# A change to a kernel

A Trainium2 kernel in raw Bass. Each change is traced through the code before it is run; then its result is given, and at the end why.

## The inputs

The reference program's inputs, by name, type and shape:

~~~text
L0_attn_x: float32 [8, 512, 128]
L0_attn_wq_w: float32 [128, 128]
L0_attn_wq_b: float32 [128]
L0_attn_wk_w: float32 [128, 128]
L0_attn_wk_b: float32 [128]
L0_attn_wv_w: float32 [128, 128]
L0_attn_wv_b: float32 [128]
L0_ffn_w1_w: float32 [512, 128]
L0_ffn_w1_s: float32 [512]
L0_ffn_w2_w: float32 [512, 128]
L0_ffn_w2_s: float32 [512]
L0_ffn_h1_w: float32 [512, 512]
L0_ffn_h1_s: float32 [512]
L0_ffn_h2_w: float32 [512, 512]
L0_ffn_h2_s: float32 [512]
L0_ffn_w3_w: float32 [128, 512]
L0_ffn_w3_s: float32 [128]
L1_attn_Wq: float32 [128, 128]
L1_attn_Wk: float32 [128, 128]
L1_attn_Wv: float32 [128, 128]
L1_attn_Wo: float32 [128, 128]
L1_ffn_w_gate: float32 [352, 128]
L1_ffn_w_up: float32 [352, 128]
L1_ffn_w_down: float32 [128, 352]
L2_attn_norm_w: float32 [128]
L2_attn_Wq: float32 [128, 128]
L2_attn_bq: float32 [128]
L2_attn_Wk: float32 [128, 128]
L2_attn_bk: float32 [128]
L2_attn_Wv: float32 [128, 128]
L2_attn_bv: float32 [128]
L2_attn_Wo: float32 [128, 128]
L2_attn_bo: float32 [128]
L2_ffn_wqkv: float32 [2, 128, 1536]
L2_ffn_q_scale: float32 [2, 64]
L2_ffn_k_scale: float32 [2, 64]
L2_ffn_wo: float32 [2, 512, 128]
L2_ffn_ln_g: float32 [2, 128]
L2_ffn_ln_b: float32 [2, 128]
L2_ffn_w1: float32 [2, 128, 682]
L2_ffn_b1: float32 [2, 682]
L2_ffn_w2: float32 [2, 341, 128]
L2_ffn_b2: float32 [2, 128]
L3_attn_Wk: float32 [32, 128]
L3_attn_Wv: float32 [32, 128]
L3_attn_Wq: float32 [32, 128]
L3_attn_Wo: float32 [128, 32]
L3_attn_ckw: float32 [32, 4]
L3_attn_ckb: float32 [32]
L3_attn_cvw: float32 [32, 4]
L3_attn_cvb: float32 [32]
L3_attn_cqw: float32 [32, 4]
L3_attn_cqb: float32 [32]
L3_attn_mW1: float32 [32, 32]
L3_attn_mW2: float32 [32, 32]
L3_attn_aW: float32 [32, 128]
L3_attn_ab: float32 [32]
L3_attn_eW: float32 [32, 128]
L3_attn_eb: float32 [32]
L3_attn_tW: float32 [32, 128]
L3_attn_tb: float32 [32]
L3_attn_norm_g: float32 [128]
L3_attn_gW: float32 [128, 128]
L3_attn_gb: float32 [128]
L3_ffn_w12: float32 [8, 512, 128]
L3_ffn_w3: float32 [8, 128, 256]
L3_ffn_gate_w: float32 [8, 128]
~~~

## The kernel

This version passes the check below. Parts that the changes do not touch are left out, as marked.

~~~python
from contextlib import ExitStack
import numpy as np
import concourse.bass as bass
from concourse import mybir
F32 = mybir.dt.float32
BF16 = mybir.dt.bfloat16
U32 = mybir.dt.uint32
U16 = mybir.dt.uint16
ALU = mybir.AluOpType
ACT = mybir.ActivationFunctionType
AX = mybir.AxisListType
P = 128
BATCH, T, D = 8, 512, 128
NT = T // P
H, HD = 16, 8
NG = H // 4
EPS_LN, EPS_RMS = 1e-5, 1e-6
NEG = -1.0e30
HID0 = 512
I1, BLK = 352, 16
INNER, LH, LD, WIN, HID2 = 512, 8, 64, 64, 341
DM, CH = 32, 64
E3, H3 = 8, 256
BELOW = 1.0 - 2.0 ** -22
NOW = 3
# ... lines 26 to 31 stand in the diff
    def tick(self, ins):
        self.n += 1
        ins.then_inc(self.sem, 1)
    def wait(self):
        if self.n:
            self.eng.wait_ge(self.sem, self.n)
    def do(self, ins):
        self.tick(ins)
        self.wait()
class Kit:
# ... lines 42 to 57 left out
        self.saved, self.spread = self.rows[i][0], self.rows[i][1:]
    def clear_last(self, engine, rows=None, factor=False):
# ... lines 60 to 64 left out
        for sems in cleared:
            assert [s.num for s in sems] == list(range(sems[0].num, sems[0].num + len(sems)))
            engine.sem_clear(range(sems[0].num, sems[0].num + len(sems)))
NAMED = {}
def sbuf(nc, ctx, name, shape, dt=F32):
# ... lines 70 to 74 left out
    for _ in range(n):
        nc.tensor.matmul(K.ps[:, bank, :], K.identb[:, :], K.filler[:, :], start=True, stop=True)
def fp4_blocks(nc, ch, V, Q, a, acc, sc, rs, npart, n):
# ... lines 78 to 80 left out
    A = a[0:npart, 0:n]
# ... lines 82 to 91 left out
    upper = A.bitcast(U16).rearrange("p (n two) -> p n two", two=2)[:, :, 1]
# ... lines 93 to 96 left out
    ch.do(nc.vector.tensor_tensor(A, A, C, ALU.add))
    yield
    ch.do(nc.vector.tensor_tensor(A, A, C, ALU.subtract))
    yield
    ch.do(nc.vector.tensor_tensor(blocks(Q), blocks(A), spread(s), ALU.mult))
    yield
def quantize_weights(nc, K, w, q, scr, ch, quantized):
    values = w[:, :, :].rearrange("p c d -> p (c d)")
    yield from fp4_blocks(nc, ch, values, q[:, :, :].rearrange("p c d -> p (c d)"), *scr, P, 9 * D)
    nc.vector.engine_nop().then_inc(quantized, 1)
def weight_turns(K, q):
    turns = []
# ... lines 109 to 119 stand in the diff
    return (values, sbuf(nc, ctx, "fp4_steps", [P, n], BF16),
            sbuf(nc, ctx, "fp4_scale", [P, n // BLK]), sbuf(nc, ctx, "fp4_rscale", [P, n // BLK]))
def prepare(nc, K, layer, beside=None, then=None, save=None):
    (vec, var_ready, rstd_ready, xn_ready, turned, xnT_ready, xr_ready, xr_turned, xrT_ready, projected,
     first, left, parts_ready, shifted) = K.pool[38:52]
    v_used = K.pool[37]
    beside = beside or Beside().start(nc)
    rms = layer == 2
    if then:
        shift = copy_shifted(nc, K, turned, shifted, 6, NT)
        then = then(shifted)
    bq = K.b2_q[:, 0:1] if rms else None
    bk = K.b2_k[:, 0:1] if rms else None
    with ExitStack() as tmp:
        rest = sbuf(nc, tmp, "rest", [P, 2, T])
        parts = K.parts
        srcT = K.xrT if rms else sbuf(nc, tmp, "prep_xnT", [P, T])
        with nc.Block() as block:
            @block.sync
            def _(sp):
# ... lines 140 to 142 left out
                for m in range(2):
                    sp.wait_ge(parts_ready, m + 1)
                    sp.dma_start(K.parts_d[m].rearrange("i p t -> p i t"),
                                 parts[:, m, :, :]).then_inc(K.saved, 16)
# ... lines 147 to 210 left out
            def _(pe):
# ... lines 212 to 217 left out
                for t in range(NT):
                    pe.wait_ge(xn_ready, t + 1)
                    nc.tensor.transpose(K.ps[:, 6, t * P:(t + 1) * P], (K.y if rms else K.xn)[:, t, :],
                                        K.ident[:, :]).then_inc(turned, 1)
# ... lines 222 to 244 left out
            def _(act):
                if rms:
                    act.wait_ge(xr_turned, NT)
                    nc.scalar.activation(K.xrT[:, :], K.ps[:, 7, :], ACT.Identity,
                                         scale=K.rmsw_col[:, 0:1]).then_inc(xrT_ready, 1)
                    shift[0](act)
                else:
                    act.wait_ge(turned, NT)
                    nc.scalar.activation(srcT[:, :], K.ps[:, 6, :], ACT.Identity).then_inc(xnT_ready, 1)
# ... lines 254 to 259 left out
                for m in range(2):
                    act.wait_ge(left, m + 1)
                    nc.scalar.activation(parts[:, m, 1, :], rest[:, m, :], ACT.Identity).then_inc(first, 1)
# ... lines 263 to 266 left out
def spread_loads(nc, K, engine, queries=True, keys=True, groups=range(NG)):
    engine.wait_ge(K.saved, 32)
    for g in groups:
        heads = slice(4 * g, 4 * g + 4)
        part = lambda m: K.parts_d[m].rearrange("i (d h) t -> i d h t", d=HD)[:, :, heads, :]
        for i in range(3):
            rows = slice(24 * i, 24 * i + 24)
            if queries:
                engine.dma_start(K.qs[rows, heads, :],
                                 part(0)[i].unsqueeze(0).to_broadcast([3, HD, 4, T])).then_inc(K.spread[g], 16)
            if keys:
                engine.dma_start(K.ks[rows, heads, :], part(1)).then_inc(K.spread[g], 16)
# ... lines 279 to 298 left out
def attention(nc, K, causal, wo=None, bo=None, combine=True, beside=None, after_store=False,
# ... lines 300 to 304 left out
    if causal:
        items = [(0, (0, 1, 2, 3)), (1, (0, 1)), (1, (2, 3))] + [(t, (j,)) for t in (2, 3) for j in range(4)]
        by_step = (0, 1, 2, 3, 5, 6, 8, 9, 11)
    else:
        items = [(t, (j,)) for j in range(4) for t in range(NT)]
# ... lines 310 to 316 left out
    def at_step(s):
# ... lines 318 to 321 left out
        second = [2 * a, 2 * a + 1] if 0 <= a < 8 * NG else []
# ... lines 323 to 326 left out
    for s in range(STEPS):
        _, maxima, second, _, _ = at_step(s)
# ... lines 329 to 332 left out
    with ExitStack() as tmp:
# ... lines 334 to 338 left out
        with nc.Block() as block:
            @block.tensor
            def _(pe):
                def bank_read(*use):
                    if place[use] >= 3:
                        kind, n = uses[place[use] - 3]
                        pe.wait_ge(exped if kind == "second" else lo_ready, n + 1)
# ... lines 346 to 378 left out
                for s in range(STEPS):
                    first, maxima, second, weigh, back = at_step(s)
                    for g in maxima:
# ... lines 382 to 386 left out
                        mm.then_inc(turned, 1)
                    for g in back:
# ... lines 389 to 393 left out
                        if waits_first and second:
# ... lines 395 to 444 left out
            def _(act):
                for s in range(-beside.BEFORE, STEPS):
                    _, maxima, second, weigh, _ = at_step(s)
                    for g in maxima:
                        act.wait_ge(turned, g + 1)
                        if g >= 2:
                            act.wait_ge(rows, 32 * (g - 1))
                        nc.scalar.activation(mparts[:, g % 2, 0, :], K.ps[0:4, bank("maxima", g), :],
                                             ACT.Identity).then_inc(hi_ready, 1)
# ... lines 454 to 462 left out
                    for q in weigh:
                        g, k = divmod(q, NT)
                        if k == NT - 1:
# ... lines 466 to 468 left out
                            nc.scalar.activation(oT[:, g % 2, :], K.ps[:, 5, :], ACT.Identity).then_inc(oT_ready, 1)
                    beside.run(beside.on_scalar, s)
                beside.run(beside.on_scalar)
                if wo is not None:
                    act.wait_ge(att_turned, 1)
                    act.wait_ge(oturned, NG)
                    nc.scalar.activation(oT[:, 0, :], K.ps[:, 0, :], ACT.Identity).then_inc(attT_ready, 1)
# ... lines 476 to 559 left out
class TernaryFfn(Beside):
# ... lines 561 to 564 left out
        self.nc, self.K = nc, K
# ... lines 566 to 570 left out
        nc, K = self.nc, self.K
        for layer, (w, src) in enumerate(((K.w0_h1, self.h), (K.w0_h2, self.g))):
# ... lines 573 to 592 left out
        nc, K = self.nc, self.K
        for layer, (s, dst) in enumerate(((K.s0_h1, self.g), (K.s0_h2, self.h))):
# ... lines 595 to 603 left out
    def vector(self, dve):
        nc, K = self.nc, self.K
        yield self.OUT_STEP + NT
        dve.wait_ge(self.out_done, 1)
        nc.vector.tensor_tensor(K.g[:, :, :], K.ps[:, 6, :].rearrange("p (t d) -> p t d", t=NT),
                                K.s0_3[:, :].unsqueeze(1).to_broadcast([P, NT, D]), ALU.mult).then_inc(self.g_in, 1)
# ... lines 610 to 614 left out
class Fp4Ffn(Beside):
# ... lines 616 to 622 left out
        self.nc, self.K = nc, K
# ... lines 624 to 633 left out
    def tensor(self, pe):
        nc, K = self.nc, self.K
# ... lines 636 to 639 left out
        mm.then_inc(self.turned, 1)
# ... lines 641 to 671 left out
    def scalar(self, act):
        nc, K = self.nc, self.K
        yield self.XQ_STEP
        act.wait_ge(self.turned, 1)
        nc.scalar.activation(self.xqT[:, :], K.ps[:, 7, :], ACT.Identity).then_inc(self.xqT_ready, 1)
        for t in range(NT):
            yield self.UP_STEPS[t]
            act.wait_ge(self.projected, t + 1)
            nc.scalar.activation(self.h[:, t, :], K.ps[:, 6, 0:I1], ACT.Silu).then_inc(self.silu_done, 1)
        for c in range(3):
# ... lines 682 to 684 left out
            nc.scalar.activation(self.hT[0:n, c, :], K.ps[0:n, 6 + c % 2, :], ACT.Identity).then_inc(self.hT_ready, 1)
# ... lines 686 to 690 left out
        nc, K = self.nc, self.K
# ... lines 692 to 694 left out
        for _ in fp4_blocks(nc, ch, K.xn[:, :, :].rearrange("p t d -> p (t d)"),
                            self.xq[:, :, :].rearrange("p t d -> p (t d)"), *self.scr, P, NT * D):
# ... lines 697 to 708 left out
        for _ in fp4_blocks(nc, ch, flat, flat, *self.scr, P, NT * I1):
# ... lines 710 to 718 left out
        self.nc, self.K = nc, K
# ... lines 720 to 723 left out
        self.late = range(E3 - len(self.DOWN), E3)
# ... lines 725 to 731 left out
        nc, K = self.nc, self.K
# ... lines 733 to 771 left out
        nc, K = self.nc, self.K
# ... lines 773 to 779 left out
        nc, K = self.nc, self.K
# ... lines 781 to 814 left out
        nc, K = self.nc, self.K
# ... lines 816 to 826 left out
        self.nc, self.K = nc, K
# ... lines 828 to 830 left out
        self.late = range(E3 - len(self.DOWN), E3)
# ... lines 832 to 834 left out
        nc, K = self.nc, self.K
# ... lines 836 to 840 left out
        nc, K = self.nc, self.K
# ... lines 842 to 848 left out
class MiddleExpert(Beside):
    EXPERT = NOW
    UP, READ = ((1.5, 2.5), (7.5, 9.5)), (5, 11)
    PRODUCTS, DOWN, OUT = (5, 11), (14.5, 16.5, 18.5, 20.5), 23
    def __init__(self, nc, K, slots):
        self.nc, self.K = nc, K
# ... lines 855 to 857 left out
        nc, K = self.nc, self.K
# ... lines 859 to 876 left out
    def scalar(self, act):
        nc, K = self.nc, self.K
        for c in range(2):
            yield self.READ[c]
            if c == 0:
                act.wait_ge(K.saved, 32)
# ... lines 883 to 886 left out
            nc.scalar.activation(self.gate, K.ps[:, 6, :], ACT.Identity, scale=0.5).then_inc(self.read, 1)
            nc.scalar.activation(self.value, K.ps[:, 7, :], ACT.Identity).then_inc(self.read, 1)
# ... lines 889 to 893 left out
    def gpsimd(self, pool):
        nc, K = self.nc, self.K
# ... lines 896 to 908 left out
        pool.wait_ge(self.first_added, len(range(NOW + TAIL, E3)))
        y = K.y_experts[:, :, :].rearrange("p t d -> p (t d)")
        nc.gpsimd.tensor_tensor(y, y, self.gate, ALU.add).then_inc(self.used, 1)
class TailExpert(Beside):
    EXPERT = NOW + 1
    UP, HID = ((26.5, 27.5), (32.2, 33.5)), (34, 35.5)
    READ = 29, 35
# ... lines 916 to 918 left out
        self.nc, self.K = nc, K
# ... lines 920 to 923 left out
        nc, K = self.nc, self.K
# ... lines 925 to 942 left out
    def scalar(self, act):
        nc, K = self.nc, self.K
# ... lines 945 to 953 left out
        nc.scalar.activation(self.slots[1], y, ACT.Identity, scale=0.5).then_inc(self.y_halved, 1)
    def vector(self, dve):
        nc, K = self.nc, self.K
# ... lines 957 to 976 left out
        nc, K = self.nc, self.K
# ... lines 978 to 988 left out
    while any(d is not None for d in due):
# ... lines 990 to 1015 left out
def copy_shifted(nc, K, turned, shifted, bank, turns=1):
    def scalar(act):
        act.wait_ge(turned, turns)
        nc.scalar.activation(K.shT[0:64, :], K.ps[0:64, bank, :], ACT.Identity).then_inc(shifted, 1)
    def vector(dve):
        nc.vector.memset(K.shT[64:128, 0:1], 0.0)
        dve.wait_ge(turned, turns)
        nc.vector.tensor_copy(K.shT[64:128, 1:T], K.ps[64:128, bank, 0:T - 1]).then_inc(shifted, 1)
    return scalar, vector
def local_qkv(nc, K, ctx, shifted):
    (projected, squared, v_copied, summed, clipped, rn_ready, rotated, q_scaled, k_scaled,
     qk_turned, copied, vec, added, k_added) = K.pool[0:14]
# ... lines 1028 to 1036 left out
    def tensor(pe, banks_free):
# ... lines 1038 to 1047 left out
        def turn(t):
            for m in range(2):
                pe.wait_ge((q_scaled, k_scaled)[m], t + 1)
                if t:
                    pe.wait_ge(copied, 2 * t - 1 + m)
# ... lines 1053 to 1069 left out
    def scalar(act):
        def copy(t):
            act.wait_ge(qk_turned, 2 * t + 1)
            nc.scalar.activation(K.qT[:, :, t * P:(t + 1) * P],
                                 K.ps[:, 6, :].rearrange("p (h t) -> p h t", t=P),
                                 ACT.Identity).then_inc(copied, 1)
            act.wait_ge(qk_turned, 2 * t + 2)
            nc.scalar.activation(K.kT[:, :, t * P:(t + 1) * P],
                                 K.ps[:, 7, :].rearrange("p (h t) -> p h t", t=P),
                                 ACT.Identity).then_inc(copied, 1)
        for t in range(NT):
# ... lines 1081 to 1086 left out
            nc.scalar.activation(K.v_tm[t], K.ps[:, b + 2, :], ACT.Identity).then_inc(v_copied, 1)
# ... lines 1088 to 1093 left out
    def vector(dve):
        ch = Chain(dve, vec)
        for t in range(NT):
# ... lines 1097 to 1110 left out
            for m, (cos, sin) in enumerate(((K.cosq, K.sinq), (K.cosk, K.sink))):
                src = K.ps[:, b + m, :].rearrange("p (h two d) -> p h two d", two=2, d=LD // 2)
# ... lines 1113 to 1144 left out
def local_attention(nc, K, L):
# ... lines 1146 to 1149 left out
    with ExitStack() as tmp:
# ... lines 1151 to 1155 left out
        with nc.Block() as block:
# ... lines 1157 to 1164 left out
            def _(pe):
# ... lines 1166 to 1182 left out
                def turn(w):
# ... lines 1184 to 1188 left out
                    for e in range(2):
                        if w:
                            pe.wait_ge((copied, kept)[e], w)
# ... lines 1192 to 1198 left out
                        mm.then_inc(turned, 1)
                def weigh(p):
                    pe.wait_ge(copied, 2 * p + 2)
                    pe.wait_ge(kept, 2 * p + 2)
# ... lines 1203 to 1237 left out
            def _(dve):
# ... lines 1239 to 1252 left out
                def copy(w):
                    p, u = divmod(w, 2)
                    first, n = blocks(u)
                    dve.wait_ge(turned, 2 * w + 1)
                    if p >= 2 and u == 0:
                        dve.wait_ge(weighed, p - 1)
                    nc.vector.tensor_copy(pT[:, p % 2, 0, first * P:(first + n) * P],
                                          K.ps[:, 4, 0:n * P]).then_inc(copied, 1)
# ... lines 1261 to 1278 left out
            def _(act):
                def exps(w):
                    u = w % 2
                    act.wait_ge(lowered, w + 1)
                    if w >= RING:
                        act.wait_ge(turned, 2 * (w - RING + 1))
# ... lines 1285 to 1290 left out
                def copy(w):
                    p, u = divmod(w, 2)
                    first, n = blocks(u)
                    act.wait_ge(turned, 2 * w + 2)
                    if p >= 2 and u == 0:
                        act.wait_ge(weighed, p - 1)
                    nc.scalar.activation(pT[:, p % 2, 1, first * P:(first + n) * P], K.ps[:, 5, 0:n * P],
                                         ACT.Identity).then_inc(kept, 1)
                def output(p):
                    act.wait_ge(weighed, p + 1)
                    nc.scalar.activation(K.oT[:, p, :], K.ps[:, 6, :], ACT.Identity).then_inc(oT_ready, 1)
# ... lines 1302 to 1322 left out
class Glu(Beside):
# ... lines 1324 to 1327 left out
        self.nc, self.K, self.L = nc, K, L
# ... lines 1329 to 1339 left out
    def tensor(self, pe):
        nc, K, L = self.nc, self.K, self.L
# ... lines 1342 to 1355 left out
        mm.then_inc(self.turned, 1)
# ... lines 1357 to 1379 left out
        nc, K, L = self.nc, self.K, self.L
# ... lines 1381 to 1411 left out
        nc, K = self.nc, self.K
# ... lines 1413 to 1416 left out
    def scalar(self, act):
        nc, K, L = self.nc, self.K, self.L
        self.shift_act(act)
        yield self.TURN_STEP
        act.wait_ge(self.turned, 1)
        nc.scalar.activation(self.hnT[:, :], K.ps[:, self.turn_bank, :], ACT.Identity, scale=K.ln2_g[L][:, 0:1],
                             bias=K.ln2_b[L][:, 0:1]).then_inc(self.hnT_ready, 1)
        for c in range(3):
# ... lines 1425 to 1429 left out
            nc.scalar.activation(self.gl[0:n, c % 2, :], K.ps[0:n, self.up_banks[c % len(self.up_banks)][1], :],
                                 ACT.Gelu, bias=K.b2_up[L][0:n, 3 + c:4 + c]).then_inc(self.gelu_done, 1)
class GluThenQkv(Glu):
# ... lines 1433 to 1455 left out
    def tensor(self, pe):
        yield from super().tensor(pe)
        nc, K = self.nc, self.K
# ... lines 1459 to 1464 left out
        for step, t, i in self.steps(0, 5, 7, 8):
            yield step
            b, tile = self.BANKS[t], slice(t * P, (t + 1) * P)
            if i == 0:
# ... lines 1469 to 1472 left out
                else:
                    pe.wait_ge(self.copied, 2 * [u for u in range(t) if self.BANKS[u] == b][-1] + 2)
# ... lines 1475 to 1497 left out
        pe.wait_ge(self.copied, 2 * max(t for t in range(NT) if self.BANKS[t] == (0, 1)) + 2)
    def scalar(self, act):
        yield from super().scalar(act)
        nc, K = self.nc, self.K
        yield self.Y_STEP
        self.shift2[0](act)
        for step, t, i in self.steps(1, 6, 8, 9):
# ... lines 1505 to 1512 left out
            elif i == 6:
                act.wait_ge(self.v_done, t + 1)
                nc.scalar.activation(K.late_v[t], K.ps[:, b[0], :], ACT.Identity).then_inc(self.v_copied, 1)
            else:
                m = i - 8
                act.wait_ge(self.qk_turned, 2 * t + m + 1)
                nc.scalar.activation((K.late_qT, K.late_kT)[m][:, :, tile],
                                     K.ps[:, b[1 - m], :].rearrange("p (h t) -> p h t", t=P),
                                     ACT.Identity).then_inc(self.copied, 1)
    def vector(self, dve):
        yield from super().vector(dve)
        nc, K = self.nc, self.K
# ... lines 1525 to 1528 left out
        for step, t, i in self.steps(2, 3, 4, 5, 6):
# ... lines 1530 to 1558 left out
            else:
# ... lines 1560 to 1569 left out
                src = K.ps[:, b[m], :].rearrange("p (h two d) -> p h two d", two=2, d=LD // 2)
# ... lines 1571 to 1581 left out
        nc, K = self.nc, self.K
# ... lines 1583 to 1607 left out
def normalise_next(nc, K, dve, normed=None):
    vec, var_ready, rstd_ready = K.pool[64:67]
# ... lines 1610 to 1624 left out
    _, var_ready, rstd_ready = K.pool[64:67]
    pool.wait_ge(var_ready, 1)
    nc.gpsimd.tensor_tensor(K.rstd[:, 0:NT], K.var[:, 0:NT], K.neghalf[:, 0:NT], ALU.pow).then_inc(rstd_ready, 1)
class NextQkv(Beside):
    TURN, PROJECT, ADD, ROTATE, SUM, TURN_BACK, FIRST = 1, 3, (4, 5, 7, 8), 9, 11, 15, 15
    REST, SECOND, THIRD, GATES, GATED = 15, (17, 18), (19, 21), (20, 21, 26, 27), (22, 23, 27, 28)
    def __init__(self, nc, K, ctx, gate_landed=None, part=None):
        self.nc, self.K, self.gate_landed = nc, K, gate_landed
# ... lines 1633 to 1638 left out
        self.rest = sbuf(nc, ctx, "rest", [P, 2, T])
        self.a = sbuf(nc, ctx, "silu_a", [P, 2, T])
        self.warm = sbuf(nc, ctx, "warm", [P, 1])
    def tensor(self, pe):
        nc, K = self.nc, self.K
# ... lines 1644 to 1646 left out
        mm.then_inc(self.turned, 1)
# ... lines 1648 to 1671 left out
    def scalar(self, act):
        nc, K = self.nc, self.K
        yield self.TURN
        act.wait_ge(self.turned, 1)
        nc.scalar.activation(self.xnT[:, :], K.ps[:, 4, :], ACT.Identity).then_inc(self.xnT_ready, 1)
        yield self.FIRST
        nc.scalar.activation(self.warm[:, :], K.neghalf[:, 0:1], ACT.Silu)
        for m in range(2):
            act.wait_ge(self.qk_turned, m + 1)
            nc.scalar.activation(K.parts[:, m, 0, :], K.ps[:, 4 + m, :], ACT.Identity).then_inc(self.first, 1)
        for m in range(2):
            yield self.SECOND[m]
            act.wait_ge(self.left, m + 1)
            nc.scalar.activation(K.parts[:, m, 1, :], self.rest[:, m, :], ACT.Identity).then_inc(self.first, 1)
# ... lines 1686 to 1693 left out
        nc, K = self.nc, self.K
# ... lines 1695 to 1734 left out
    def store_parts(self, sp):
        for m in range(2):
            sp.wait_ge(self.parts_ready, m + 1)
            sp.dma_start(self.K.parts_d[m].rearrange("i p t -> p i t"),
                         self.K.parts[:, m, :, :]).then_inc(self.K.saved, 16)
# ... lines 1740 to 1746 left out
class GatedNorm(Beside):
    GATE, NORM = 20, 24
    def __init__(self, nc, K, glu):
        self.nc, self.K, self.glu = nc, K, glu
        self.silu_done, self.vec, self.var_ready, self.rstd_ready, self.xn_ready, self.turned, self.evac = K.pool[0:7]
    def tensor(self, pe):
        nc, K = self.nc, self.K
# ... lines 1754 to 1758 left out
        mm.then_inc(self.turned, 1)
    def scalar(self, act):
        nc, K = self.nc, self.K
# ... lines 1762 to 1765 left out
        act.wait_ge(self.turned, 1)
        nc.scalar.activation(K.xnT[:, :], K.ps[:, 7, :], ACT.Identity).then_inc(self.evac, 1)
    def vector(self, dve):
        nc, K = self.nc, self.K
# ... lines 1770 to 1787 left out
        nc, K = self.nc, self.K
# ... lines 1789 to 1792 left out
def last_feed_forward(nc, K, ctx):
    gate_landed, reloaded = K.pool[51:53]
    with ExitStack() as tmp:
# ... lines 1796 to 1799 left out
        with nc.Block() as block:
# ... lines 1801 to 1827 left out
            def _(sp):
                K.clear_last(sp)
                for i, (dst, src) in enumerate(K.w0_loads):
                    sp.dma_start(dst, src).then_inc(gate_landed if i < 2 else reloaded, 16)
# ... lines 1832 to 1836 left out
def experts(nc, K, b):
# ... lines 1838 to 1841 left out
    with ExitStack() as tmp:
# ... lines 1843 to 1859 left out
        with nc.Block() as block:
# ... lines 1861 to 1895 left out
            def _(act):
                for n in range(2 * NOW):
# ... lines 1898 to 1905 left out
                    if n == 1:
                        act.wait_ge(projected, 1)
                        nc.scalar.activation(raw[:, 3:T + 3], K.ps[0:96, 4, :], ACT.Identity).then_inc(raw_ready, 1)
# ... lines 1909 to 1922 left out
            def _(dve):
                ch = Chain(dve, vec)
                nc.vector.memset(raw[:, 0:3], 0.0).then_inc(raw_ready, 1)
                nc.vector.tensor_scalar(bias[:, :], K.b3_aet[0:64, 0:1], 0.5, None, ALU.mult).then_inc(halved, 1)
# ... lines 1927 to 2038 left out
def masks():
# ... lines 2040 to 2043 left out
    band0 = np.where(c < WIN, NEG, band).astype(np.float32)
    return np.concatenate([np.eye(P, dtype=np.float32), mq, mq.T, band0, band, band], axis=1)
def build_kernel(nc, A, out):
    NAMED.clear()
    with ExitStack() as ctx:
        K = Kit(nc, ctx)
        K.ps = ctx.enter_context(nc.psum_tensor("banks", [P, 8, 512], F32))
        K.x_d = nc.dram_tensor("x_scratch", [BATCH, T, D], F32, kind="Internal").ap()
        K.fac_d = nc.dram_tensor("factor_scratch", [BATCH + 1, T, D], F32, kind="Internal").ap()
        K.parts_d = nc.dram_tensor("parts_scratch", [2, 3, H * HD, T], BF16, kind="Internal").ap()
        K.kvq_d = nc.dram_tensor("kvq_scratch", [BATCH, 96, T], F32, kind="Internal").ap()
        K.aet_d = nc.dram_tensor("aet_scratch", [BATCH, 96, T], F32, kind="Internal").ap()
        def sb(name, shape, dt=F32, c=ctx):
            return sbuf(nc, c, name, shape, dt)
        K.ident = sb("ident", [P, P])
        K.neghalf = sb("neghalf", [P, 2 * NT * LH])
        K.stats = sb("stats", [P, NT, 6])
# ... lines 2061 to 2068 stand in the diff
            batch_loop(nc, K, loop, A, out)
        with ExitStack() as mem:
            memory(nc, K, mem, A, out)
def batch_loop(nc, K, ctx, A, out):
    def sb(name, shape, dt=F32):
        return sbuf(nc, ctx, name, shape, dt)
    def x_tiles(b):
        return A["x"][b, :, :].rearrange("(t p) d -> p t d", p=P)
    shown, projects, gates, tables, first, soon, late = [], [], [], [], [], [], []
    def whole(name, src=None, bc=False, loads=late):
        src = A[name] if src is None else src
        shape = ([P] + list(src.shape)) if bc else list(src.shape)
        t = sb(name + "_s", shape)
        ap = src.partition_broadcast(P) if bc else src
        full = tuple(slice(None) for _ in shape)
        loads.append((t[full], ap[full] if not bc else ap))
        return t
    K.w0_qkv = whole("w0_qkv", loads=projects)
    K.b0_qkv = whole("b0_qkv", bc=True, loads=projects)
    shared = sb("shared", [P, 11 * T])
    K.w0_h1, K.w0_h2 = [shared[:, 4 * T * i:4 * T * (i + 1)].rearrange("p (k n) -> p k n", n=T) for i in range(2)]
    K.w0_1, K.w0_2 = shared[:, 8 * T:9 * T], shared[:, 9 * T:10 * T]
    K.w0_3 = shared[:, 10 * T:11 * T].rearrange("p (k n) -> p k n", n=D)
    K.w0_loads = [(K.w0_1, A["w0_1"][:, :]), (K.w0_2, A["w0_2"][:, :])] + [
        (t, A[n][:, :, :]) for t, n in ((K.w0_h1, "w0_h1"), (K.w0_h2, "w0_h2"), (K.w0_3, "w0_3"))]
    gates.extend(K.w0_loads[0:2])
    soon.extend(K.w0_loads[2:])
    K.late_qT, K.late_kT = K.w0_h1, K.w0_h2
    late_v = [shared[:, (8 + t) * T:(9 + t) * T] for t in range(NT - 1)]
# ... lines 2098 to 2138 stand in the diff
    K.v32 = sb("v32", [P, NT, H, 32])
    K.late_v = late_v + [K.xnT[:, :]]
    K.identb = sb("identb", [P, P], BF16)
    K.filler = sb("filler", [P, T], BF16)
    K.mask_q = sb("mask_q", [P, P], BF16)
    K.mask_k = sb("mask_k", [P, P], BF16)
    K.mask_bands = sb("mask_bands", [P, 3, P + WIN], BF16)
    K.region = sb("region", [P, 4, T])
    K.qs, K.ks = sb("qs", [P, H, T], BF16), sb("ks", [P, H, T], BF16)
    K.qT, K.kT, K.v_tm = K.late_qT, K.late_kT, K.late_v
    K.oT = K.region
    with ExitStack() as tmp:
        K.xr = sbuf(nc, tmp, "xr", [P, NT, D])
        K.parts = sbuf(nc, tmp, "parts", [P, 2, 3, T], BF16)
        consts = masks()
        ct = sbuf(nc, tmp, "consts", [P, consts.shape[1]])
# ... lines 2155 to 2158 left out
        sines = scr[0][:, 0:NT * 2 * D].rearrange("p (t d) -> p t d", t=NT)
        pads = [w4[96:P, 2, :], w4[96:P, 5, :], w4[:, 8, 96:P]]
        shown.append((K.xn[:, :, :], x_tiles(0)))
        projects.insert(0, (K.ident[:, :], nc.inline_tensor(np.eye(P, dtype=np.float32), name="ident_c").ap()))
        tables.append((tabs[:, :, :, :], nc.inline_tensor(xpos_tables(), name="xpos_c").ap()))
        tables.append((qks[:, :, :, :], A["qk_scales"].partition_broadcast(P)))
        tables.append((ct[:, :], nc.inline_tensor(consts, name="masks_c").ap()))
        for c, n in ((0, "w_gate"), (3, "w_up")):
# ... lines 2167 to 2176 stand in the diff
                engine.dma_start(dst, src).then_inc(landed, 16)
        with nc.Block() as block:
            @block.sync
            def _(sp):
                fetch(sp, shown, shown_in)
                fetch(sp, projects[2::2], projects_in)
                fetch(sp, gates[1:], gates_in)
                fetch(sp, tables[1:], tables_in)
# ... lines 2185 to 2191 stand in the diff
            def _(act):
                fetch(act, projects[0:1], projects_in)
                fetch(act, projects[1::2], projects_in)
                fetch(act, gates[0:1], gates_in)
                fetch(act, tables[0:1], tables_in)
                nxt.run(nxt.on_scalar, nxt.TURN)
                fetch(act, first[1::2], first_in)
# ... lines 2199 to 2206 stand in the diff
                nc.gpsimd.memset(K.neghalf[:, :], -0.5).then_inc(half_set, 1)
                ch.do(nc.gpsimd.memset(K.v32[:, :, :, :], 0.0))
                nc.gpsimd.memset(K.v32[:, :, :, HD:HD + 1], 1.0).then_inc(v_set, 1)
                pool.wait_ge(half_set, 1)
                next_power(nc, K, pool)
                pool.wait_ge(K.pool[66], 1)
                nc.gpsimd.memset(K.filler[:, :], 1.0)
# ... lines 2214 to 2225 stand in the diff
                normalise_next(nc, K, dve, nxt.normed)
                dve.wait_ge(tables_in, 16 * len(tables))
                for L in range(2):
                    for m, t in enumerate((K.cosq[L], K.sinq[L], K.cosk[L], K.sink[L])):
                        nc.vector.tensor_tensor(t[:, :, :], tabs[:, m, :, :],
                                                qks[:, L, m, :].unsqueeze(1).to_broadcast([P, NT, LD]), ALU.mult)
                o = 0
                for t in (K.identb[:, :], K.mask_q[:, :], K.mask_k[:, :], *[K.mask_bands[:, i, :] for i in range(3)]):
                    n = t.shape[1]
                    nc.vector.tensor_copy(t, ct[:, o:o + n])
                    o += n
                dve.wait_ge(projects_in, 16 * len(projects))
                dve.wait_ge(v_set, 1)
                nxt.run(nxt.on_vector, nxt.THIRD[1])
                dve.wait_ge(first_in, 16 * len(first))
                steps = quantize_weights(nc, K, w4, q4, scr, ch, quantized)
                for gate in nxt.GATED:
                    next(steps)
# ... lines 2244 to 2252 stand in the diff
                pe.wait_ge(nxt.normed, NT)
# ... lines 2254 to 2260 stand in the diff
        with ExitStack() as tmp:
            attention(nc, K, False, beside=TernaryFfn(nc, K, tmp), after_store=True, fetched=True, x_in=K.xn)
        with ExitStack() as prep:
            K.parts = sbuf(nc, prep, "parts", [P, 2, 3, T], BF16)
            probs = sbuf(nc, prep, "early", [P, 12, T])
            ffn = Fp4ThenExperts(nc, K, prep, probs).start(nc)
            K.use_rows(1)
            prepare(nc, K, 1, beside=ffn)
            attention(nc, K, True, K.w1_o, beside=ffn, waits_first=10, probs=probs)
# ... lines 2270 to 2289 left out
def memory(nc, K, ctx, A, out):
    def sb(name, shape, dt=F32):
        return sbuf(nc, ctx, name, shape, dt)
    G, J, R = 2, 4, 4
# ... lines 2294 to 2302 left out
        sb(n, [P, G, T]) for n in ("om_s", "et_s", "E_all", "impulse", "A_all", "B_all")]
# ... lines 2304 to 2306 left out
    W, S, Wd, Sd, WS = [sb(n, [P, 2, G, 32]) for n in ("W", "S", "W_decayed", "S_decayed", "S_share")]
# ... lines 2308 to 2311 left out
    sg_f, sg_t, sg_r, h_t, dp_f, z_sq, hr, hra, hrb, ds, dst = [
        sb(n, [P, P]) for n in ("sg_f", "sg_t", "sg_r", "h_tok", "dp", "dz_sq", "hr", "hr_a", "hr_b",
                                "ds", "ds_part")]
# ... lines 2315 to 2346 left out
    bank = lambda use: RING[use % len(RING)]
# ... lines 2348 to 2363 left out
    with nc.Block() as block:
        @block.sync
        def _(sp):
            drained(sp)
            sp.dma_start(mean_w[:, :, :], nc.inline_tensor(mean, name="mean_c").ap()).then_inc(mean_in, 16)
            for b in (0, 4, 1, 5, 2, 6, 3, 7):
                sp.dma_start(aet[0:96, b, :], K.aet_d[b, :, :]).then_inc(aet_in[b % 4], 16)
                if b == 4:
                    for dst_, src in consts:
                        sp.dma_start(dst_, src).then_inc(const_in, 16)
            for m, dst_ in enumerate((k_in, v_in, q_f)):
                src = K.kvq_d[:, 32 * m:32 * m + 32, :].rearrange("(g j) p t -> j p g t", j=J)
                for j in range(J):
                    sp.dma_start(dst_[32 * j:32 * j + 32, :, :], src[j]).then_inc(q_in if m == 2 else kvq_in, 16)
# ... lines 2378 to 2383 left out
            for j in range(J):
                sp.dma_start(wo[32 * j:32 * j + 32, j, :], A["w3_o"]).then_inc(wo_in, 16)
# ... lines 2386 to 2397 left out
        def _(act):
# ... lines 2399 to 2413 left out
            def tokens(dst_, turned, use, n):
                act.wait_ge(turned, n + 1)
                src = K.ps[:, bank(use + n), :].rearrange("p (c d) -> p c d", d=P)
                nc.scalar.activation(dst_[:, 4 * n:4 * n + 4, :], src, ACT.Identity).then_inc(t_copied, 1)
                if dst_ is k_t:
                    nc.scalar.activation(ksq[:, 4 * n:4 * n + 4, :], src, ACT.Square).then_inc(k_squared, 1)
# ... lines 2420 to 2432 left out
            def keep(c):
                act.wait_ge(r_done, c + 1)
                nc.scalar.activation(at(ret, c), K.ps[:, 5:7, 0:CH], ACT.Identity).then_inc(kept, 1)
# ... lines 2436 to 2448 left out
            def spread_retrieved(c):
# ... lines 2450 to 2454 left out
                for j in range(J):
                    q = slice(32 * j, 32 * j + 32)
                    nc.scalar.activation(hr_bd[q, :, j, :], g2(hr[:, :])[q, :, :], ACT.Identity).then_inc(hbd_done, 1)
            for c in range(NCH):
# ... lines 2459 to 2464 left out
                if c:
                    act.wait_ge(w2_turned, c)
                    for j in range(J):
                        q = slice(32 * j, 32 * j + 32)
                        nc.scalar.activation(W2_bd[q, 0, :, q], W2[q, :, :], ACT.Identity).then_inc(w3_done, 1)
# ... lines 2470 to 2479 left out
                if c:
                    act.wait_ge(s_done, c)
                    for j in range(J):
                        q = slice(32 * j, 32 * j + 32)
                        nc.scalar.activation(S_bd[q, c % R, :, :, q].rearrange("p m g d -> p (m g) d"),
                                             S[q, :, :, :].rearrange("p m g d -> p (m g) d"), ACT.Identity).then_inc(s_bd, 1)
# ... lines 2486 to 2507 left out
        def _(pe):
# ... lines 2509 to 2594 left out
            def first_retrieval(c):
# ... lines 2596 to 2600 left out
                if c >= 2:
                    pe.wait_ge(kept, c - 1)
# ... lines 2603 to 2609 left out
            def second_retrieval(c):
# ... lines 2611 to 2613 left out
                if c:
                    pe.wait_ge(kept, c)
                retrieve(c, W2T_bd, g2(hra[:, :]), g2(hrb[:, :]), 1, m2, r_done)
            def project(i):
                t, g = order[i]
                pe.wait_ge(wo_in, 16 * J)
                pe.wait_ge(kept, 2 * t + 2)
# ... lines 2621 to 2694 left out
        def _(pool):
# ... lines 2696 to 2703 left out
            nc.gpsimd.tensor_copy(C[:, :, :].rearrange("p j (c t) -> p (j c) t", t=CH),
                                  ident2[:, :].unsqueeze(1).to_broadcast([P, J * NCH, CH])).then_inc(ident_set, 1)
# ... lines 2706 to 2760 left out
        def _(dve):
# ... lines 2762 to 2772 left out
            def first_weights():
# ... lines 2774 to 2778 left out
                for bd, src, done in ((W1T_bd, W[:, 0, :, :], w1_done), (W2T_bd, W[:, 1, :, :], w2_done),
                                      (W2_bd, W2[:, :, :], w3_done)):
                    nc.vector.tensor_tensor(first_bd(bd, 0), diagonal(src), mask, ALU.mult).then_inc(done, 1)
# ... lines 2782 to 2861 left out
            for c in range(NCH):
# ... lines 2863 to 2868 left out
                nc.vector.tensor_tensor(ds[:, :], h_t[:, :], dst[:, :], ALU.subtract).then_inc(ds_done, 1)
# ... lines 2870 to 2943 left out
def lay_out(i):
# ... lines 2945 to 2948 left out
    tiles = lambda w: c(np.asarray(w).reshape(-1, P, w.shape[-1]).transpose(1, 0, 2))
# ... lines 2950 to 2971 left out
    for L in range(2):
# ... lines 2973 to 2978 left out
        for m in range(2):
            up[3 * m:3 * m + 3].reshape(-1)[:HID2] = b1[m * HID2:(m + 1) * HID2]
        t[f"b2_up{L}"] = c(up.T)
        t[f"b2_down{L}"] = c(i["L2_ffn_b2"][L])
        t[f"ln2_g{L}"], t[f"ln2_b{L}"] = col(i["L2_ffn_ln_g"][L]), col(i["L2_ffn_ln_b"][L])
        q, k = np.asarray(i["L2_ffn_q_scale"][L]), np.asarray(i["L2_ffn_k_scale"][L])
        sc.append(np.stack([q, np.concatenate([q[half:], q[:half]]), k, np.concatenate([k[half:], k[:half]])]))
    t["qk_scales"] = c(np.stack(sc))
    t["w3_up"] = c(np.asarray(i["L3_ffn_w12"]).transpose(2, 0, 1))
    t["w3_down"] = c(np.asarray(i["L3_ffn_w3"]).transpose(2, 0, 1).reshape(2, P, E3, D).transpose(1, 2, 0, 3))
    t["w3_gate"] = T_("L3_ffn_gate_w")
    t["w3_kvq"] = c(j("L3_attn_Wk", "L3_attn_Wv", "L3_attn_Wq").T)
    t["w3_aet"] = c(j("L3_attn_aW", "L3_attn_eW", "L3_attn_tW").T)
    t["w3_g"] = T_("L3_attn_gW")
    t["g3_b"], t["norm3"] = c(i["L3_attn_gb"]), c(i["L3_attn_norm_g"])
    t["conv_w"] = j("L3_attn_ckw", "L3_attn_cvw", "L3_attn_cqw")
    t["conv_b"] = j("L3_attn_ckb", "L3_attn_cvb", "L3_attn_cqb").reshape(96, 1)
    t["b3_aet"] = j("L3_attn_ab", "L3_attn_eb", "L3_attn_tb").reshape(96, 1)
# ... lines 2997 to 3002 stand in the diff
    from concourse.bass_utils import run_bass_kernel_spmd as _run
    nc = _bacc.Bacc("TRN2", target_bir_lowering=False, num_devices=1)
    arrays = {f"in_{n}": np.ascontiguousarray(a) for n, a in lay_out(inputs).items()}
    A = {n[3:]: nc.dram_tensor(n, a.shape, mybir.dt.from_np(a.dtype), kind="ExternalInput").ap()
         for n, a in arrays.items()}
    out = nc.dram_tensor("out_0", (BATCH, T, D), F32, kind="ExternalOutput").ap()
    build_kernel(nc, A, out)
    r = _run(nc, [arrays], core_ids=[0])
    return r.results[0]["out_0"]
~~~

## The check

Each version is built for the chip and then run in the instruction-level simulator with its race detector on. The run must end, and the outputs must be finite and agree with the reference within bounds. A version can fail by a data race, a semaphore race, a deadlock, NaN or inf, wrong values, a read of memory that it has not written, or a refusal by the build. The simulator fills memory that was never written with NaN and refuses most reads of bytes that still belong to an earlier tile.

## Change 1, to the kernel above

~~~diff
--- before.py
+++ after.py
@@ -26,6 +26,31 @@
 TAIL = 2
 NCH = T // CH
 POOLS, EXPERTS = (58, 72), 24
+KEPT = (("w3_up_late", (E3 - NOW, 4 * P)), ("w3_down_late", (E3 - NOW, 2, D)), ("w3_g", (D,)), ("g3_b", (D,)),
+        ("norm3", (D,)))
+SECOND = (("w1_q", (D,)), ("w1_k", (D,)), ("w1_v", (D,)), ("w1_o", (D,)), ("w2_q", (D,)), ("w2_k", (D,)),
+          ("w2_v", (D,)), ("w2_ao", (D,)), ("b2_q", (1,)), ("b2_k", (1,)), ("rmsw_col", (1,)), ("b2_v", (D,)),
+          ("b2_ao", (D,)), ("rmsw", (D,)))
+BY_LAYER = (("w2_qkv", (3 * INNER,)), ("w2_o", (4, D)), ("w2_up", (2 * HID2,)), ("b2_up", (6,)), ("b2_down", (D,)),
+            ("ln2_g", (1,)), ("ln2_b", (1,)), ("w2_down", (3, D)))
+LAYERS = tuple((f"{n}{L}", shape) for L in range(2) for n, shape in BY_LAYER)
+FOURTH = (("w3_up_now", (NOW, 4 * P)), ("w3_down_now", (NOW, 2, D)), ("w3_gate", (E3,)), ("w3_kvq", (96,)),
+          ("w3_aet", (96,)), ("conv_w", (4,)), ("conv_b", (1,)), ("b3_aet", (1,)), ("iota8", (E3,)))
+PACKS = {"kept": KEPT, "second": SECOND, "layers": LAYERS, "fourth": FOURTH}
+def packed(tile, pack):
+    views, o = {}, 0
+    for name, shape in PACKS[pack]:
+        n = int(np.prod(shape))
+        view = tile[:, o:o + n]
+        if len(shape) == 2:
+            view = view.rearrange("p (a b) -> p a b", b=shape[1])
+        elif len(shape) == 3:
+            view = view.rearrange("p (a b c) -> p a b c", b=shape[1], c=shape[2])
+        views[name] = view
+        o += n
+    return views
+def pack_width(pack):
+    return sum(int(np.prod(shape)) for _, shape in PACKS[pack])
 class Chain:
     def __init__(self, eng, sem):
         self.eng, self.sem, self.n = eng, sem, 0
@@ -109,11 +134,10 @@
     for m in range(2):
         for c in range(3):
             n = min(P, I1 - c * P)
-            turns.append((q[0:n, 3 * m + c, :], n, K.ps[:, m, c * P:c * P + n],
-                          K.w_gu[:, m * I1 + c * P:m * I1 + c * P + n]))
+            turns.append((q[0:n, 3 * m + c, :], n, K.ps[:, m, c * P:c * P + n]))
     for c in range(3):
         n = min(P, I1 - c * P)
-        turns.append((q[:, 6 + c, 0:n], P, K.ps[0:n, 2 + c, 0:P], K.w_down[0:n, c, :]))
+        turns.append((q[:, 6 + c, 0:n], P, K.ps[0:n, 2 + c, 0:P]))
     return turns
 def fp4_scratch(nc, ctx, n, values=None):
     values = sbuf(nc, ctx, "fp4_abs", [P, n]) if values is None else values
@@ -2061,8 +2085,10 @@
         K.mv = sb("mv", [P, NT, 2])
         K.var = sb("var", [P, 2 * NT])
         K.rstd = sb("rstd", [P, 2 * NT])
-        K.up_late, K.down_late = sb("up_late", [P, E3 - NOW, 4 * P]), sb("down_late", [P, E3 - NOW, 2, D])
-        K.w3_g, K.g3_b, K.norm3 = sb("w3_g", [P, D]), sb("g3_b", [P, D]), sb("norm3", [P, D])
+        K.kept = sb("kept", [P, pack_width("kept")])
+        kept = packed(K.kept, "kept")
+        K.up_late, K.down_late = kept["w3_up_late"], kept["w3_down_late"]
+        K.w3_g, K.g3_b, K.norm3 = kept["w3_g"], kept["g3_b"], kept["norm3"]
         K.xnT, K.pb, K.y_experts = sb("xnT", [P, T]), sb("pb", [P, NT, E3]), sb("y_experts", [P, NT, D])
         K.g = sb("g", [P, NT, D])
         with ExitStack() as loop:
@@ -2098,41 +2124,30 @@
     K.s0_1, K.s0_2 = [whole(n, loads=projects) for n in ("s0_1", "s0_2")]
     K.s0_h1, K.s0_h2 = [whole(n, loads=soon) for n in ("s0_h1", "s0_h2")]
     K.s0_3 = whole("s0_3", bc=True, loads=soon)
-    K.w1_q, K.w1_k, K.w1_v, K.w1_o = [whole(n) for n in ("w1_q", "w1_k", "w1_v", "w1_o")]
+    views = {}
+    for n in ("second", "layers", "fourth"):
+        tile = sb(n, [P, pack_width(n)])
+        views.update(packed(tile, n))
+        late.append((tile[:, :], A[n][:, :]))
+    late.insert(0, (K.kept[:, :], A["kept"][:, :]))
+    K.w1_q, K.w1_k, K.w1_v, K.w1_o = [views[n] for n in ("w1_q", "w1_k", "w1_v", "w1_o")]
     K.w_gu = sb("w_gu", [P, 2 * I1])
     K.w_down = sb("w_down", [P, 3, D])
-    K.w2_q, K.w2_k, K.w2_v, K.w2_ao = [whole(n) for n in ("w2_q", "w2_k", "w2_v", "w2_ao")]
-    K.b2_q, K.b2_k = whole("b2_q"), whole("b2_k")
-    K.rmsw_col = whole("rmsw_col", A["rmsw"].unsqueeze(1))
-    K.b2_v, K.b2_ao, K.rmsw = [whole(n, bc=True) for n in ("b2_v", "b2_ao", "rmsw")]
-    K.w2_qkv, K.w2_o, K.w2_up, K.w2_down, K.b2_up, K.b2_down, K.ln2_g, K.ln2_b = [], [], [], [], [], [], [], []
-    for L in range(2):
-        K.w2_qkv.append(whole(f"w2_qkv{L}"))
-        K.w2_o.append(whole(f"w2_o{L}"))
-        K.w2_up.append(whole(f"w2_up{L}"))
-        K.b2_up.append(whole(f"b2_up{L}"))
-        K.b2_down.append(whole(f"b2_down{L}", bc=True))
-        K.ln2_g.append(whole(f"ln2_g{L}"))
-        K.ln2_b.append(whole(f"ln2_b{L}"))
-        w = sb(f"w2_down{L}_s", [P, 3, D])
-        n = HID2 - 2 * P
-        late.append((w[:, 0:2, :], A[f"w2_down{L}"][0:2 * P, :].rearrange("(c p) d -> p c d", p=P)))
-        late.append((w[0:n, 2, :], A[f"w2_down{L}"][2 * P:HID2, :]))
-        K.w2_down.append(w)
-    up_now, down_now = [sb(n, [P, NOW] + list(A[n].shape[2:])) for n in ("w3_up", "w3_down")]
-    for now, rest, n in ((up_now, K.up_late, "w3_up"), (down_now, K.down_late, "w3_down")):
-        late.append((now[:], A[n][:, 0:NOW]))
-        late.append((rest[:], A[n][:, NOW:E3]))
+    K.w2_q, K.w2_k, K.w2_v, K.w2_ao = [views[n] for n in ("w2_q", "w2_k", "w2_v", "w2_ao")]
+    K.b2_q, K.b2_k, K.rmsw_col = [views[n] for n in ("b2_q", "b2_k", "rmsw_col")]
+    K.b2_v, K.b2_ao, K.rmsw = [views[n] for n in ("b2_v", "b2_ao", "rmsw")]
+    K.w2_qkv, K.w2_o, K.w2_up, K.b2_up, K.b2_down, K.ln2_g, K.ln2_b, K.w2_down = [
+        [views[f"{n}{L}"] for L in range(2)]
+        for n in ("w2_qkv", "w2_o", "w2_up", "b2_up", "b2_down", "ln2_g", "ln2_b", "w2_down")]
+    up_now, down_now = views["w3_up_now"], views["w3_down_now"]
     K.w3_up = lambda e: up_now[:, e] if e < NOW else K.up_late[:, e - NOW]
     K.w3_down = lambda e: down_now[:, e] if e < NOW else K.down_late[:, e - NOW]
-    K.w3_gate, K.w3_kvq, K.w3_aet = [whole(n) for n in ("w3_gate", "w3_kvq", "w3_aet")]
-    late.extend([(K.w3_g[:, :], A["w3_g"]), (K.g3_b[:, :], A["g3_b"].partition_broadcast(P)),
-                 (K.norm3[:, :], A["norm3"].partition_broadcast(P))])
-    K.conv_w, K.conv_b, K.b3_aet = whole("conv_w"), whole("conv_b"), whole("b3_aet")
+    K.w3_gate, K.w3_kvq, K.w3_aet = [views[n] for n in ("w3_gate", "w3_kvq", "w3_aet")]
+    K.conv_w, K.conv_b, K.b3_aet = [views[n][0:96, :] for n in ("conv_w", "conv_b", "b3_aet")]
+    K.iota8 = views["iota8"]
     cos, sin = rope_tables()
     K.rope_cos = whole("rope_cos", nc.inline_tensor(cos, name="rope_cos_c").ap(), loads=projects)
     K.rope_sin = whole("rope_sin", nc.inline_tensor(sin, name="rope_sin_c").ap(), loads=projects)
-    K.iota8 = whole("iota8", nc.inline_tensor(np.arange(E3, dtype=np.float32), name="iota8_c").ap(), bc=True)
     K.cosq, K.sinq, K.cosk, K.sink = [[sb(f"{n}{L}", [P, NT, LD]) for L in range(2)]
                                       for n in ("cosq", "sinq", "cosk", "sink")]
     K.x, K.xn, K.att = [sb(n, [P, NT, D]) for n in ("x", "xn", "att")]
@@ -2167,10 +2182,13 @@
             first.append((w4[:, c:c + 2, :], A[n][0:2 * P, :].rearrange("(c p) d -> p c d", p=P)))
             first.append((w4[0:I1 - 2 * P, c + 2, :], A[n][2 * P:I1, :]))
         first.append((w4[:, :, :].rearrange("p c d -> p (c d)")[:, 6 * D:6 * D + I1], A["w_downr"]))
+        ones = np.full((2, H * T // 2), 0x3F803F80, np.uint32).view(np.float32)
+        soon.append((K.ks[72:74, :, :].rearrange("p h t -> p (h t)").bitcast(F32),
+                     nc.inline_tensor(ones, name="ones_c").ap()))
         K.late_loads = len(late)
         turns = weight_turns(K, q4)
-        (shown_in, projects_in, gates_in, tables_in, first_in, soon_in, ones_set, v_set, half_set, vec, pvec, quantized,
-         turned, copied) = K.pool[0:14]
+        (shown_in, projects_in, gates_in, tables_in, first_in, soon_in, v_set, half_set, vec, pvec, quantized,
+          turned, copied) = K.pool[0:13]
         nxt = NextQkv(nc, K, tmp, gates_in, sines).start(nc)
         def fetch(engine, loads, landed):
             for dst, src in loads:
@@ -2185,7 +2203,6 @@
                 fetch(sp, first[0::2], first_in)
                 fetch(sp, soon[0::2], soon_in)
                 nxt.store_parts(sp)
-                sp.wait_ge(ones_set, 1)
                 spread_loads(nc, K, sp, keys=False)
                 sp.wait_ge(soon_in, 16 * len(soon))
             @block.scalar
@@ -2199,8 +2216,11 @@
                 fetch(act, soon[1::2], soon_in)
                 act.wait_ge(projects_in, 16 * len(projects))
                 nxt.run(nxt.on_scalar)
-                act.wait_ge(ones_set, 1)
                 spread_loads(nc, K, act, queries=False)
+                act.wait_ge(turned, 6)
+                nc.scalar.activation(K.w_gu[:, I1:2 * I1], K.ps[:, 1, 0:I1], ACT.Identity).then_inc(copied, 1)
+                act.wait_ge(turned, 8)
+                nc.scalar.activation(K.w_down[:, 1, :], K.ps[:, 3, 0:P], ACT.Identity).then_inc(copied, 1)
             @block.gpsimd
             def _(pool):
                 ch = Chain(pool, pvec)
@@ -2214,12 +2234,11 @@
                 nc.gpsimd.memset(K.xnT[:, :], 0.0)
                 nc.gpsimd.memset(K.pb[:, :, :], 0.0)
                 nc.gpsimd.memset(K.y_experts[:, :, :], 0.0)
-                pool.wait_ge(gates_in, 16 * len(gates))
+                pool.wait_ge(K.saved, 32)
                 fetch(pool, late, K.late_landed)
             @block.vector
             def _(dve):
                 ch = Chain(dve, vec)
-                nc.vector.memset(K.ks[64:96, :, :], 1.0).then_inc(ones_set, 1)
                 for pad in pads:
                     ch.do(nc.vector.memset(pad, 1.0))
                 dve.wait_ge(shown_in, 16 * len(shown))
@@ -2244,9 +2263,12 @@
                     nxt.run(nxt.on_vector, gate)
                 for _ in steps:
                     pass
-                dve.wait_ge(turned, len(turns))
-                for _, _, ps, dst in turns:
-                    nc.vector.tensor_copy(dst, ps).then_inc(copied, 1)
+                dve.wait_ge(turned, 3)
+                nc.vector.tensor_copy(K.w_gu[:, 0:I1], K.ps[:, 0, 0:I1]).then_inc(copied, 1)
+                for c in (0, 2):
+                    n = min(P, I1 - c * P)
+                    dve.wait_ge(turned, 7 + c)
+                    nc.vector.tensor_copy(K.w_down[0:n, c, :], K.ps[0:n, 2 + c, 0:P]).then_inc(copied, 1)
             @block.tensor
             def _(pe):
                 pe.wait_ge(projects_in, 16 * len(projects))
@@ -2254,7 +2276,7 @@
                 nxt.run(nxt.on_tensor)
                 pe.wait_ge(nxt.h_ready, 4)
                 pe.wait_ge(quantized, 1)
-                for src, n, ps, _ in turns:
+                for src, n, ps in turns:
                     nc.tensor.transpose(ps, src, K.ident[0:n, 0:n]).then_inc(turned, 1)
         K.next_stage()
     with nc.Fori(0, BATCH, hint_back_edge=True) as b:
@@ -2997,6 +3019,26 @@
     t["w3_o"] = T_("L3_attn_Wo")
     w1, w2 = np.asarray(i["L3_attn_mW1"]), np.asarray(i["L3_attn_mW2"])
     t["mem_w"] = c(np.stack([w1.T, w2.T, w2], axis=1))
+    for n in ("w3_up", "w3_down"):
+        w = t.pop(n)
+        t[n + "_now"], t[n + "_late"] = w[:, 0:NOW], w[:, NOW:E3]
+    for L in range(2):
+        w = np.zeros((3 * P, D), np.float32)
+        w[0:HID2] = t[f"w2_down{L}"]
+        t[f"w2_down{L}"] = tiles(w)
+    t["rmsw_col"] = t["rmsw"].reshape(P, 1)
+    t["iota8"] = np.arange(E3, dtype=np.float32)
+    for pack, table in PACKS.items():
+        whole = np.zeros((P, pack_width(pack)), np.float32)
+        o = 0
+        for n, shape in table:
+            a, width = np.asarray(t.pop(n)), int(np.prod(shape))
+            if a.ndim == 1:
+                whole[:, o:o + width] = a
+            else:
+                whole[0:len(a), o:o + width] = a.reshape(len(a), width)
+            o += width
+        t[pack] = whole
     return t
 def kernel(**inputs):
     import concourse.bacc as _bacc
~~~

### Trace

1. Hunks in order.
- Tables `KEPT`, `SECOND`, `LAYERS`, `FOURTH`; new `packed` and `pack_width`.
- `weight_turns` drops its fourth tuple member.
- `K.kept` replaces five tiles; `up_late`, `down_late`, `w3_g`, `g3_b`, `norm3` become views.
- `batch_loop`: tiles `second`, `layers`, `fourth`; `late` becomes four loads.
- `soon` gains a DMA of ones into `K.ks[72:74]`; `ones_set` leaves, `K.pool[0:13]`.
- sync and scalar lose the `ones_set` wait; scalar gains two PSUM copies.
- gpsimd waits `K.saved` instead of `gates_in` before `late`.
- vector loses the `ks` memset and copies three PSUM pieces instead of nine.
- tensor unpacks three values; `lay_out` builds the packs.

2. Pack widths. Kept: 5·512 + 5·2·128 + 3·128 = 4224 words. Second: 8·128 + 3 + 3·128 = 1411. Layers, per layer: 1536 + 512 + 682 + 6 + 128 + 1 + 1 + 384 = 3250, so 6500. Fourth: 1536 + 768 + 8 + 96 + 96 + 4 + 1 + 1 + 8 = 2518. `packed` and the loop in `lay_out` both walk `PACKS[pack]` in table order with the same `np.prod(shape)`, so offsets agree. The largest row is 26000 bytes. The same items existed as separate tiles before, so space barely moves.

3. Does each array fit its slot? `w3_up` is transpose(2,0,1), hence [128, 8, 512]; `w[:, 0:NOW]` gives 3·512 and the rest 5·512. `w3_down` is [128, 8, 2, 128], splitting into 3 and 5. `b2_up` is `up.T`, [128, 6]. One-dimensional entries (`b2_down`, `g3_b`, `norm3`, `b2_v`, `b2_ao`, `rmsw`, `iota8`) take `whole[:, o:o + width] = a`, the broadcast that `partition_broadcast(P)` gave. `rmsw_col` is created before `rmsw` is popped. `conv_w`, `conv_b`, `b3_aet` have 96 rows, land in `whole[0:len(a), ...]`, and are read through `views[n][0:96, :]`. The makers of `w1_*` and `w2_q` are left out; the earlier `whole(n)` loads took their shapes as they came.

4. `w2_down`: the old loads put row c·128+p at [p, c]. The new one pads 341 rows to 384 with zeros and applies `tiles`, which reshapes to (3, 128, 128) and transposes to [p, c, d]. The same placement results, with rows 85..127 of chunk 2 zero instead of unwritten.

5. Do the views still work where tiles stood? `up_now[:, e]` indexes a three-dimensional access pattern partially, as `part(0)[i]` already does. Views keep dim 0 as the partition, so the Trainium skill's rule that an operand's partitions come from dim 0 alone is kept. Offsets count fp32 words, so each operand start is 4-byte aligned.

6. Late loads: after the diff every printed `whole` call names `projects` or `soon`, so `late` holds four entries, with `kept` inserted first. `K.late_loads = len(late)` is taken after that. The consumer's wait on `K.late_landed` is left out; the count it would take is stored in `K.late_loads`. Nothing printed in the setup block reads a late view: the projection there uses `projects` and `gates`, and the FP4 weights come through `first`.

7. Could `pool.wait_ge(K.saved, 32)` never pass? `store_parts` adds 16 for m = 0 and 16 for m = 1, so 32 is both DMAs complete. `store_parts` stands before any wait in sync for late data and waits on `parts_ready`. The `neghalf`, `v32` and `next_power` work on gpsimd stands ahead of the new wait, and `fetch(pool, late, ...)` is the last printed call there. No printed piece of `NextQkv` in this block needs the late loads, so no cycle appears. Sync and scalar already wait for the same 32 in `spread_loads`; one more reader of an only-growing value adds no ambiguity.

8. Did `gates_in` guard memory for those loads? Targets are `K.kept` and three tiles allocated from `ctx`, not overlaid on `shared`. Writing them later conflicts with nothing printed in the block.

9. The ones: `K.ks[72:74]` flattened is 2 × 8192 bf16, and as F32 2 × 4096; the constant is (2, 16·512/2) = (2, 4096). 0x3F803F80 holds two bf16 1.0 values, and as fp32 it is finite. No cast occurs, so an HWDGE queue is legal. `soon` was 6 entries and is now 7; sync takes indices 0, 2, 4, 6 and scalar 1, 3, 5; the closing `sp.wait_ge(soon_in, 16 * len(soon))` asks 112 = 7·16.

10. Does the DMA race with the keys? `spread_loads` writes `rows = slice(24*i, 24*i+24)` for i = 0..2, thus partitions 0..71. Rows 72, 73 are disjoint, so dropping `ones_set` removes only the ordering that the old overlap on 64..71 needed. The ones land before sync leaves the block.

11. Rows 74..95 formerly held 1.0 and are now unwritten. Does attention read them? The matmul's row range is left out. The printed side: `mparts[:, g % 2, 0, :]` is a high part beside a low one, with 32 increments of `rows` per group, two DMAs, which fits two extra query rows, 72 and 73. No printed line writes `qs` above 71 in setup, so a contraction to 96 would already have met unwritten `qs`. This is an inference, and the riskiest hidden spot.

12. PSUM turns. Increments 1..3 fill bank 0 (columns 0–127, 128–255, 256–351), 4..6 bank 1, 7 bank 2, 8 bank 3, 9 bank 4. Matmuls complete in program order per the Trainium skill, and the increment sits on each transpose.
- Vector waits 3, reads bank 0 columns 0..351: all written.
- Scalar waits 6, reads bank 1; destination `w_gu[:, 352:704]`.
- Vector c = 0 waits 7: bank 2, n = 128. c = 2 waits 9: bank 4, n = 96, as transposed into `K.ps[0:96, 4, 0:128]`.
- Scalar waits 8: bank 3, `w_down[:, 1, :]`, 128 rows.
Together they cover the nine former copies.

13. Bank collision? TensorE is always in a later bank than the one released, and each reader owns its bank: 0, 2, 4 for vector, 1, 3 for scalar. The `h_ready` and `quantized` waits before the transposes are unchanged, so earlier users of banks 0..4 stand as they did.

14. Can scalar stall the block? Its new waits follow `spread_loads`; `turned` needs `quantized`, which vector raises after `first_in`, and scalar issued its `first` share earlier. Vector's gate steps are fed by `nxt.run(nxt.on_scalar)`, which is complete before the new waits. No printed wait reads `copied`, so increments from two engines cannot be confused.

15. Semaphore unpacking: 13 names against `K.pool[0:13]`; the later names move down by one, all inside the range owned before. Printed uses of `ones_set` are all removed, and the tensor loop unpacks the three members that `weight_turns` now gives.

16. Weighing: no fault follows from a printed line. The riskiest new access is the contraction over `K.ks`, now with only rows 72 and 73 filled by the ones DMA; `sp.wait_ge(soon_in, 16 * len(soon))` closes its ordering and the two-row `mparts` scheme supports its extent. The remaining doubt is in the hidden row range and the hidden late wait. The forecast is that the version will pass.

Verdict before the run: it passes the check (chance of passing: 86 in 100).

### Result

The version passed the check. It also gave the right result on a Trainium2 chip.

## Why change 1 passed

A near version failed with a data race:

~~~text
PsumBankConflict: PSUM bank conflict (core 0): DVE READ(banks) and the earlier PE WRITE(banks) both use PSUM bank 0, partitions 0-31, and nothing orders them: the earlier instruction is PE instruction #27 and engine DVE is only synchronized with PE instructions through #25.
Prior Instruction I-316 :  PE Matmult out=[dt.float32@banks_set+256:[[4096, 128], [1, 96]]] in=[dt.float32@ident_set:[[128, 96], [1, 96]], dt.float32@wq4_set+256:[[1152, 96], [1, 128]]] start_tensor_calc=True stop_tensor_calc=True is_transpose=True tile_size=(128, 128) tile_position=(0, 0)  update:S[odd11]++1
[cut]
~~~

From that version to this one (the hunks that bear on the fault; 2 others are left out):

~~~diff
--- before.py
+++ after.py
@@ -2219,8 +2218,8 @@
                 nxt.run(nxt.on_scalar)
                 spread_loads(nc, K, act, queries=False)
-                for i, (_, _, ps, dst) in enumerate(turns):
-                    if i % 2:
-                        act.wait_ge(turned, i + 1)
-                        nc.scalar.activation(dst, ps, ACT.Identity).then_inc(copied, 1)
+                act.wait_ge(turned, 6)
+                nc.scalar.activation(K.w_gu[:, I1:2 * I1], K.ps[:, 1, 0:I1], ACT.Identity).then_inc(copied, 1)
+                act.wait_ge(turned, 8)
+                nc.scalar.activation(K.w_down[:, 1, :], K.ps[:, 3, 0:P], ACT.Identity).then_inc(copied, 1)
             @block.gpsimd
             def _(pool):
@@ -2265,8 +2264,10 @@
                 for _ in steps:
                     pass
-                for i, (_, _, ps, dst) in enumerate(turns):
-                    if i % 2 == 0:
-                        dve.wait_ge(turned, i + 1)
-                        nc.vector.tensor_copy(dst, ps).then_inc(copied, 1)
+                dve.wait_ge(turned, 3)
+                nc.vector.tensor_copy(K.w_gu[:, 0:I1], K.ps[:, 0, 0:I1]).then_inc(copied, 1)
+                for c in (0, 2):
+                    n = min(P, I1 - c * P)
+                    dve.wait_ge(turned, 7 + c)
+                    nc.vector.tensor_copy(K.w_down[0:n, c, :], K.ps[0:n, 2 + c, 0:P]).then_inc(copied, 1)
             @block.tensor
             def _(pe):
~~~

The place to break was the split of the nine PSUM evacuations over two engines while TensorE still writes. In the near version VectorE took the even turns with `dve.wait_ge(turned, i + 1)`. At i = 0 it waited for 1 and read bank 0. The third transpose, PE #27, writes columns 256 to 351 of that bank, and the message says DVE was synchronized only through #25, the first transpose. Disjoint columns do not help: the PSUM page says two engines on one bank and 32-partition quadrant collide whatever the addresses.

This version waits by bank. `dve.wait_ge(turned, 3)` follows all three writes of bank 0, and the later transposes go to banks 1 to 4. `act.wait_ge(turned, 6)` does the same for bank 1; turns 7, 8 and 9 each have a bank alone. Each bank also has one reader: DVE 0, 2, 4 and ACT 1, 3. In the near version ACT's turn i = 1 also read bank 0, a pair the message does not name. The kernel before the change was protected by `dve.wait_ge(turned, len(turns))`, which waits for all nine before any read.

The trace in hindsight. The forecast was right. Steps 12 and 13 decided it: increments 1 to 3 fill bank 0, 4 to 6 bank 1, 7 to 9 banks 2 to 4, and each reader waits for its bank's last increment. The near run shows that hazard is real. Step 11 rested on a guess about the attention contraction, since the row range is left out; the pass supports that rows 74 to 95 of `K.ks` are not needed. The hidden late wait of step 6 and the hidden earlier users of banks 0 to 4 in step 13 are likewise settled only by the run. Step 16 named the `K.ks` access as riskiest, while the near version broke at the PSUM banks.

To carry over. When PSUM evacuation is overlapped with TensorE's writes or split over two engines, check each wait against the last write into the whole bank and 32-partition quadrant that is not ordered after the read, and check that no two engines read one bank and quadrant with nothing to order them; waiting for only the columns read is not enough.
